# A change to a kernel

A Trainium2 kernel in raw Bass. Each change is traced through the code before it is run; then its result is given, and at the end why.

## The inputs

From the reference program:

~~~python
kernel_name = 'mk_hybrid_d1_jaxref_r8_7d905f'
~~~

The reference program's inputs, by name, type and shape:

~~~text
L0_attn_a_hidden_states: float32 [1, 1024, 256]
L0_attn_a_Wq: float32 [256, 256]
L0_attn_a_Wk: float32 [256, 256]
L0_attn_a_Wv: float32 [256, 256]
L0_attn_a_Wo: float32 [256, 256]
L0_attn_b_Wq: float32 [256, 256]
L0_attn_b_Wk: float32 [256, 256]
L0_attn_b_Wv: float32 [256, 256]
L0_attn_b_Wo: float32 [256, 256]
L0_ffn_gate_w: float32 [16, 256]
L0_ffn_w_gate: float32 [16, 256, 176]
L0_ffn_w_up: float32 [16, 256, 176]
L0_ffn_w_down: float32 [16, 176, 256]
L0_ffn_ws_gate: float32 [256, 352]
L0_ffn_ws_up: float32 [256, 352]
L0_ffn_ws_down: float32 [352, 256]
~~~

## The kernel

This version passes the check below. Parts that the changes do not touch are left out, as marked.

~~~python
import numpy as np
from contextlib import ExitStack
import concourse.bass as bass
from concourse import mybir
F32 = mybir.dt.float32
BF16 = mybir.dt.bfloat16
U32 = mybir.dt.uint32
ALU = mybir.AluOpType
ACT = mybir.ActivationFunctionType
AX = mybir.AxisListType
P = 128
S = 1024
NT = S // P
H = 256
KT = H // P
NH = 16
HD = H // NH
HH = HD // 2
LAYERS = 2
GH = 4
NG = NH // GH
PARTS = 3
NB = 6
SR = NB * HD
SA = SR + PARTS
VW = 32
HALF = 512
NQ = S // HALF
E = 16
CAP = 128
TOPK = 2
I = 176
IH = I // 2
IS = 352
IS_TILES = [(0, 128), (128, 128), (256, 96)]
EPS = 1e-5
NEG = -3.0e38
EXPERT_WORDS = KT * 2 * I + 2 * H
GROUP_WORDS = GH * S
FREED = [min(E, (g + 1) * GROUP_WORDS // EXPERT_WORDS) for g in range(NG - 1)] + [E]
STEPS = [(0, 0), (0, 1), (0, 2), (0, 3), (1, 0), (1, 4), (1, 5), (1, 6), (1, 7), (1, 1), (1, 2), (1, 3)]
NS = len(STEPS)
STEP_ENDS = {3: 0, 11: 1}
NARROW = [[] for _ in range(NT)]
WIDE = []
for t in range(NT):
    keys = (t + 1) * P
    for j in range(GH):
        if keys > HALF:
            NARROW[t].append((j, t, 0, HALF, False))
            NARROW[t].append((j, t, HALF, keys - HALF, True))
        else:
            NARROW[t].append((j, t, 0, keys, True))
        WIDE.append((j, t, 0, keys, True))
NARROWS, WIDES = sum(map(len, NARROW)), len(WIDE)
UNITS = NARROWS + (NG - 1) * WIDES
MAX_STEP = 9
def diagonal(step):
    qc, kt = step
    return kt * P >= qc * HALF
DIAGONALS = sum(diagonal(s) for s in STEPS)
def columns(step):
    qc, kt = step
    first = max(kt * P - qc * HALF, 0)
    return first, HALF - first
WORK = np.cumsum([0] + [columns(x)[1] for x in STEPS])
KEYS = np.cumsum([0] + [u[3] + P for u in WIDE] * (NG - 1))
EARLY = 8
EARLIEST = 2
def wide_until(g, s):
    knots = [(0, EARLY)] + [(i * WORK[-1] + WORK[MAX_STEP], (i + 1) * WIDES) for i in range(NG - 1)]
    keys = np.interp(g * WORK[-1] + WORK[s], [k[0] for k in knots], [KEYS[k[1]] for k in knots])
    return int(np.searchsorted(KEYS, keys - 0.5))
def wide_units(g, s):
    return range(wide_until(g, s), wide_until(g, s + 1))
def quarter(units, n):
    return units[n * len(units) // 4:(n + 1) * len(units) // 4]
def max_turns(g, s):
    return 1 + min(g + (s >= MAX_STEP), NG - 1)
ROT = NG + NG * NS * GH
def build(nc, x, wqkv, wo, gate, wgu, wdown, wsgu, wsdown, rope, out):
    ctx = ExitStack()
    with ctx:
        def sb(name, shape, dt=F32):
            return ctx.enter_context(nc.sbuf_tensor(name, shape, dt))
        def sem(name):
            return ctx.enter_context(nc.semaphore(name))
        x_sb = sb("x_sb", [P, NT, H])
        norms = sb("norms", [P, 2 * NT * H])
        xn = norms[:, 0:NT * H].rearrange("p (t d) -> p t d", t=NT)
        xnT = norms[:, NT * H:2 * NT * H].rearrange("p (k s) -> p k s", k=KT)
        oT = norms[:, :].rearrange("p (g s) -> p g s", g=NG)
        QKW, VWORDS = NG * GROUP_WORDS, NT * NH * VW
        arena = sb("arena", [P, QKW + VWORDS])
        qk_st = arena[:, 0:QKW].bitcast(BF16).rearrange("p (g b h s) -> p g b h s", g=NG, b=2, h=GH)
        v_x = arena[:, QKW:].rearrange("p (t h w) -> p t h w", t=NT, h=NH)
        GUW = KT * 2 * I
        experts = arena[:, 0:E * EXPERT_WORDS].rearrange("p (e w) -> p e w", e=E)
        wgu_sb = experts[:, :, 0:GUW].rearrange("p e (k n) -> p e k n", k=KT)
        wd_sb = experts[0:IH, :, GUW:EXPERT_WORDS].rearrange("p e (k n) -> p e k n", k=2)
        stage = sb("stage", [P, 7 * 2 * H])
        rope_a = [stage[:, 1024 * b:1024 * b + 512] for b in range(2)]
        rope_b = [stage[:, 1024 * b + 512:1024 * b + 1024] for b in range(2)]
        roped = [stage[:, 2048 + 512 * b:2560 + 512 * b] for b in range(3)]
        silu_s = [stage[:, 512 * b:512 * b + 512] for b in range(2)]
        eo = [stage[:, 1024 + 256 * b:1280 + 256 * b] for b in range(4)]
        parts_all = sb("parts_all", [P, 3 * NH * NB * HD])
        parts = parts_all[:, :].bitcast(BF16).rearrange("p (b h j d) -> p b h j d", b=3, h=2 * NH, j=NB)
        hsT = parts_all[:, 0:3 * S].rearrange("p (m s) -> p m s", m=3)
        probs_all = sb("probs", [P, 8, HALF])
        slots = probs_all[:, :, :].rearrange("p a (b d) -> p (a b) d", d=H)
# ... lines 112 to 120 left out
        before = sb("before", [P, P], BF16)
# ... lines 122 to 159 left out
        slots_dram = nc.dram_tensor("slots_dram", (E * CAP, H), F32, kind="Internal").ap()
        eo_dram = nc.dram_tensor("eo_dram", (E * CAP, H), F32, kind="Internal").ap()
        banks = ctx.enter_context(nc.psum_tensor("banks", [P, 8, HALF], F32))
        def bank(n):
            return banks[:, n, :]
        def heads(b, h):
            return qk_st[:, h // GH, b, h % GH, :]
        def chunk(c, t):
            return qk_st[0:SR, 2 * (c % 2):2 * (c % 2) + 2, c // 2, :, t * P:(t + 1) * P]
        def chunk_bank(c):
            return bank(6 + c % 2)[0:SR, :].bitcast(BF16).rearrange("p (g h s) -> p g h s", g=2, h=GH)
        def narrow_index(l, t):
            return l * UNITS + sum(len(x) for x in NARROW[:t])
        def wide_index(l, w):
            return l * UNITS + NARROWS + w
        def narrow_units(l, t):
            return list(enumerate(NARROW[t], narrow_index(l, t)))
        def use_of(l, g, s, j):
            return l * ROT + max_turns(g, s) + (g * NS + s) * GH + j
        def turn_of(l, g):
            return l * ROT if g == 0 else use_of(l, g - 1, MAX_STEP, 0) - 1
        x_loaded = [sem(f"x_loaded{t}") for t in range(NT)]
        wqkv_loaded = sem("wqkv_loaded")
        wo_loaded = sem("wo_loaded")
        rope_loaded = sem("rope_loaded")
        moe_loaded = sem("moe_loaded")
        consts_ready = sem("consts_ready")
        mask_ready = sem("mask_ready")
        zeros_ready = sem("zeros_ready")
        slots_zeroed = sem("slots_zeroed")
        moments_ready = sem("moments_ready")
        ones_loaded = sem("ones_loaded")
        rstd_ready = sem("rstd_ready")
        xn_ready = sem("xn_ready")
        xT_done = sem("xT_done")
        xnT_ready = sem("xnT_ready")
        proj_done = sem("proj_done")
        qk_done = sem("qk_done")
        rope_mul = sem("rope_mul")
        rope_sum = sem("rope_sum")
        part1_ready = sem("part1_ready")
        rest_ready = sem("rest_ready")
        part2_ready = sem("part2_ready")
        parts_ready = sem("parts_ready")
        stackT_done = sem("stackT_done")
        stackT_read_v = sem("stackT_read_v")
        stackT_read_a = sem("stackT_read_a")
        v_copied = sem("v_copied")
        v_fixed = sem("v_fixed")
        s1_done = sem("s1_done")
        s1_read = sem("s1_read")
        max_ready = sem("max_ready")
        shift_ready = sem("shift_ready")
        shift_loaded = sem("shift_loaded")
        s2_done = sem("s2_done")
        s2_read = sem("s2_read")
        masked = sem("masked")
        pv_done = sem("pv_done")
        oT_ready = sem("oT_ready")
        oback_done = sem("oback_done")
        o_ready = sem("o_ready")
        o2T_done = sem("o2T_done")
        o_T_ready = sem("o_T_ready")
        wo_done = sem("wo_done")
        attn_added = sem("attn_added")
        logits_done = sem("logits_done")
        logits_read = sem("logits_read")
        exp_in = sem("exp_in")
        exp_out = sem("exp_out")
        hot_ready = sem("hot_ready")
        rank_done = sem("rank_done")
        rank_read = sem("rank_read")
        slots_known = sem("slots_known")
        scattered = sem("scattered")
        slots_loaded = [sem(f"slots_loaded{n}") for n in range(4)]
        shared_up = sem("shared_up")
        shared_silu = sem("shared_silu")
        shared_h = sem("shared_h")
        shared_down = sem("shared_down")
        shared_added = sem("shared_added")
        expert_loaded = [sem(f"expert_loaded{e}") for e in range(E)]
        slotT_done = sem("slotT_done")
        slotT_ready = sem("slotT_ready")
        gu_done = sem("gu_done")
        silu_done = sem("silu_done")
        h_ready = sem("h_ready")
        hT_done = sem("hT_done")
        hT_ready = sem("hT_ready")
        down_done = sem("down_done")
        eo_ready = sem("eo_ready")
# ... lines 250 to 257 left out
        def _(sp):
            def load_x(t):
                sp.dma_start(x_sb[:, t, :], x[t * P:(t + 1) * P, :]).then_inc(x_loaded[t], 16)
# ... lines 261 to 275 left out
            def load_experts(l, g):
                sp.wait_ge(pv_done, (l * NG + g + 1) * NS)
                for e in range(FREED[g - 1] if g else 0, FREED[g]):
                    sp.dma_start(wgu_sb[:, e, :, :], wgu[e].rearrange("(k p) n -> p k n", p=P)).then_inc(expert_loaded[e], 16)
                    sp.dma_start(wd_sb[:, e, :, :], wdown[e].rearrange("(k p) n -> p k n", p=IH)).then_inc(expert_loaded[e], 16)
            for l in range(LAYERS):
                if l == 0:
                    sp.wait_ge(consts_ready, 1)
                else:
                    sp.wait_ge(down_done, l * E)
                for g in range(NG):
# ... lines 287 to 311 left out
        def _(pool):
            steps = [0]
            def settle(ins):
                steps[0] += 1
                ins.then_inc(pool_step, 1)
                pool.wait_ge(pool_step, steps[0])
# ... lines 318 to 333 left out
            def deviation(n, t):
                i = n * NT + t
                pool.wait_ge(moments_ready, i + 1)
                settle(nc.gpsimd.tensor_scalar(vareps[:, t:t + 1], meanvar[:, t, 1:2], EPS, None, ALU.add))
                nc.gpsimd.tensor_tensor(rstd[:, t:t + 1], vareps[:, t:t + 1], neghalf[:, 0:1], ALU.pow).then_inc(rstd_ready, 1)
            def causal(l, g, s):
                n = (l * NG + g) * NS + s
                if diagonal(STEPS[s]):
                    for pair in range(2):
                        pool.wait_ge(s2_read, use_of(l, g, s, 2 * pair + 1) + 1)
                        b = (4 * n + 2 * pair) % 8
                        blocks = probs_all[:, b:b + 2, 0:P]
                        nc.gpsimd.affine_select(out=blocks, in_=blocks, compare_op=ALU.is_ge, fill=0.0, base=0,
                                                pattern=[[0, 2], [1, P]], channel_multiplier=-1).then_inc(masked, 1)
            def split_max(l, g):
                n = l * NG + g
                pool.wait_ge(s2_read, turn_of(l, g) + 1)
                if n:
                    pool.wait_ge(shift_loaded, 16 * PARTS * n)
                settle(nc.gpsimd.tensor_copy(shift[:, 0, :], negmax[:, :]))
                settle(nc.gpsimd.tensor_tensor(negrest[:, :], negmax[:, :], shift[:, 0, :], ALU.subtract))
                settle(nc.gpsimd.tensor_copy(shift[:, 1, :], negrest[:, :]))
                nc.gpsimd.tensor_tensor(shift[:, 2, :], negrest[:, :], shift[:, 1, :], ALU.subtract).then_inc(shift_ready, 1)
            def gather(l, t):
                for k in range(TOPK):
                    nc.gpsimd.indirect_dma_start(
                        out=gathered[:, k, t, :], out_offset=None, in_=eo_dram,
                        in_offset=bass.IndirectOffsetOnAxis(ap=get_at[:, k, t:t + 1], axis=0)
                    ).then_inc(got[t], 16)
            for l in range(LAYERS):
# ... lines 364 to 378 left out
                        rest, to = roped[i % 3].rearrange("p (h d) -> p h d", d=HD), parts[:, i % 3]
                        nc.gpsimd.tensor_tensor(to[:, 0:NH, 5, :], rest[:, 0:NH], to[:, 0:NH, 1, :], ALU.subtract)
                        nc.gpsimd.tensor_tensor(to[:, NH:, 2, :], rest[:, NH:], to[:, NH:, 1, :],
                                                ALU.subtract).then_inc(parts_ready, 1)
                    if l > 0 and t + 5 < NT:
                        gather(l - 1, t + 5)
                    if t + 3 < NT:
                        deviation(2 * l, t + 3)
                nc.gpsimd.memset(v_x[:, :, :, HD + 1:VW], 0.0)
                nc.gpsimd.memset(v_x[:, :, :, HD:HD + 1], 1.0).then_inc(v_fixed, 1)
                pool.wait_ge(v_fixed, l + 1)
                split_max(l, 0)
                for g in range(NG):
                    for s in range(NS):
                        if s == MAX_STEP and g + 1 < NG:
                            split_max(l, g + 1)
                        causal(l, g, s)
                for t in range(NT):
                    deviation(2 * l + 1, t)
                pool.wait_ge(slots_known, l + 1)
                if l == 0:
                    pool.wait_ge(slots_zeroed, 16 * 8)
                else:
                    for n in range(4):
                        pool.wait_ge(slots_loaded[n], 16 * l)
                for t in range(NT):
                    for k in range(TOPK):
                        nc.gpsimd.indirect_dma_start(
                            out=slots_dram, out_offset=bass.IndirectOffsetOnAxis(ap=put_at[:, k, t:t + 1], axis=0),
                            in_=xn[:, t, :], in_offset=None, bounds_check=E * CAP - 1, oob_is_err=False
                        ).then_inc(scattered, 16)
                for n in range(4):
                    pool.wait_ge(eo_stored[n], 16 * (l + 1) * E // 4)
            for t in range(NT):
                gather(LAYERS - 1, t)
        @block.scalar
        def _(act):
            def copy_xT(n, t, b):
                act.wait_ge(xT_done, n * NT + t + 1)
                nc.scalar.copy(xnT[:, :, t * P:(t + 1) * P],
                               bank(b)[:, 0:H].rearrange("p (k s) -> p k s", k=KT)).then_inc(xnT_ready, 1)
            def copy_chunk(i, c, t):
                act.wait_ge(stackT_done, 4 * i + c + 1)
                nc.scalar.copy(chunk(c, t), chunk_bank(c)).then_inc(stackT_read_a, 1)
            def exps(l, g, s):
                n = (l * NG + g) * NS + s
                first, width = columns(STEPS[s])
                if n >= 2:
                    act.wait_ge(pv_done, n - 1)
                for j in range(GH):
                    u = use_of(l, g, s, j)
                    act.wait_ge(s2_done, u + 1)
                    nc.scalar.activation(probs_all[:, (4 * n + j) % 8, 0:width], bank(4 + u % 3)[:, 0:width],
                                         ACT.Exp, scale=HD ** -0.5).then_inc(s2_read, 1)
            def copy_oT(l, g, qc):
                end = [s for s in STEP_ENDS if STEP_ENDS[s] == qc][0]
                act.wait_ge(pv_done, (l * NG + g) * NS + end + 1)
                nc.scalar.copy(oT[:, g, qc * HALF:(qc + 1) * HALF], bank(7)).then_inc(oT_ready, 1)
            def negate_max(l, g):
                n, u = l * NG + g, turn_of(l, g)
                act.wait_ge(s2_done, u + 1)
                if n:
                    act.wait_ge(shift_ready, n)
                nc.scalar.mul(negmax[:, :], bank(4 + u % 3)[0:GH * NT, 0:P], -1.0).then_inc(s2_read, 1)
            for l in range(LAYERS):
                for t in range(2):
                    copy_xT(2 * l, t, 5)
                for t in range(NT + 2):
                    if 0 < t <= NT:
                        i = l * NT + t - 1
                        act.wait_ge(rest_ready, i + 1)
                        rest, to = roped[i % 3].rearrange("p (h j d) -> p h j d", j=1, d=HD), parts[:, i % 3]
                        nc.scalar.copy(to[:, 0:NH, 1:4:2, :], rest[:, 0:NH].to_broadcast([P, NH, 2, HD]))
                        nc.scalar.copy(to[:, NH:, 0:2, :], rest[:, NH:].to_broadcast([P, NH, 2, HD])).then_inc(part2_ready, 1)
                    if t > 1:
                        copy_chunk(l * NT + t - 2, 1, t - 2)
                    if t < NT:
                        i = l * NT + t
                        act.wait_ge(rope_sum, i + 1)
                        if i >= 3:
                            act.wait_ge(stackT_done, 4 * (i - 2))
                        whole, to = roped[i % 3].rearrange("p (h j d) -> p h j d", j=1, d=HD), parts[:, i % 3]
                        nc.scalar.copy(to[:, 0:NH, 0:5:2, :], whole[:, 0:NH].to_broadcast([P, NH, 3, HD]))
                        nc.scalar.copy(to[:, NH:, 3:6, :], whole[:, NH:].to_broadcast([P, NH, 3, HD])).then_inc(part1_ready, 1)
                    if t > 1:
                        copy_chunk(l * NT + t - 2, 3, t - 2)
                    if t < NT:
                        act.wait_ge(proj_done, l * NT + t + 1)
                        nc.scalar.copy(v_x[:, t, :, 0:HD], bank(4)[:, 0:H].rearrange("p (h d) -> p h d", h=NH)
                                       ).then_inc(v_copied, 1)
                    if t + 2 < NT:
                        copy_xT(2 * l, t + 2, 5)
                negate_max(l, 0)
                for g in range(NG):
                    for s in range(NS):
                        if s == MAX_STEP and g + 1 < NG:
                            negate_max(l, g + 1)
                        exps(l, g, s)
                        if s - 1 in STEP_ENDS:
                            copy_oT(l, g, STEP_ENDS[s - 1])
                        if s == 0 and g > 0:
                            copy_oT(l, g - 1, 1)
                copy_oT(l, NG - 1, 1)
                for t in range(NT + 5):
                    if 0 < t <= NT:
                        i = l * NT + t - 1
                        act.wait_ge(o2T_done, i + 1)
                        if i >= 2:
                            act.wait_ge(wo_done, i - 1)
                        nc.scalar.copy(o_T[:, i % 2], bank(2)[:, 0:H].rearrange("p (k s) -> p k s", k=KT)
                                       ).then_inc(o_T_ready, 1)
                    if t >= 5:
                        copy_xT(2 * l + 1, t - 5, 6 + (t - 5) % 2)
                act.wait_ge(exp_in, l + 1)
                nc.scalar.activation(ex[:, :, :], tmp[:, :, :], ACT.Exp).then_inc(exp_out, 1)
                for m in range(6):
                    i, (_, mw) = 6 * l + m, IS_TILES[m % 3]
                    act.wait_ge(shared_up, i + 1)
                    if i >= 2:
                        act.wait_ge(shared_h, i - 1)
                    nc.scalar.activation(silu_s[i % 2][0:mw, :], bank(i % 2)[0:mw, :], ACT.Silu).then_inc(shared_silu, 1)
                for e in range(E + 3):
                    if e < E:
                        i = l * E + e
                        act.wait_ge(slotT_done, i + 1)
                        if i >= 2:
                            act.wait_ge(gu_done, i - 1)
                        nc.scalar.copy(slotsT[:, i % 2], bank(4 + i % 2)[:, 0:H].rearrange("p (k s) -> p k s", k=KT)
                                       ).then_inc(slotT_ready, 1)
                    if 0 < e <= E:
# ... lines 509 to 513 left out
                    if e >= 3:
                        i = l * E + e - 3
                        act.wait_ge(down_done, i + 1)
                        if i >= 4:
                            act.wait_ge(eo_stored[i % 4], 16 * (i // 4))
                        nc.scalar.copy(eo[(e - 3) % 4], bank(6 + i % 2)[:, 0:H]).then_inc(eo_ready, 1)
        @block.vector
        def _(dve):
            steps = [0]
            def settle(ins):
                steps[0] += 1
                ins.then_inc(dve_step, 1)
                dve.wait_ge(dve_step, steps[0])
            def moments(n, t):
                if n == 0:
                    dve.wait_ge(x_loaded[t], 16)
                settle(nc.vector.bn_stats(stats[:, t, :], x_sb[:, t, :]))
                nc.vector.bn_aggr(meanvar[:, t, :], stats[:, t, :]).then_inc(moments_ready, 1)
            def normalize(n, t):
                dve.wait_ge(rstd_ready, n * NT + t + 1)
                nc.vector.tensor_scalar(xn[:, t, :], x_sb[:, t, :], meanvar[:, t, 0:1], rstd[:, t:t + 1],
                                        ALU.subtract, ALU.mult).then_inc(xn_ready, 1)
            def combine(l, t):
                dve.wait_ge(got[t], 16 * TOPK * (l + 1))
                for k in range(TOPK):
                    last = nc.vector.scalar_tensor_tensor(out=x_sb[:, t, :], in0=gathered[:, k, t, :],
                                                          scalar=topw[:, k, t:t + 1], in1=x_sb[:, t, :],
                                                          op0=ALU.mult, op1=ALU.add)
                    if k == 0:
                        settle(last)
                last.then_inc(layer_done, 1)
                dve.wait_ge(layer_done, l * NT + t + 1)
            def pass1_unit(n, b, unit, m):
                j, t, _, width, on_diagonal = unit
                dve.wait_ge(s1_done, n + 1)
                if n >= 2:
                    dve.wait_ge(s1_read, n - 1)
                scores = banks[:, b:b + 2, :].rearrange("p b n -> p (b n)")[:, 0:width] if width > HALF else bank(b)[:, 0:width]
                if on_diagonal:
                    nc.vector.tensor_tensor_reduce(
                        out=dump[:, n % 2, 0:width], in0=scores, in1=mask[:, S - width:S], scale=1.0, scalar=NEG,
                        op0=ALU.add, op1=ALU.max, accum_out=rowmax[:, m, j, t:t + 1]).then_inc(s1_read, 1)
                else:
                    nc.vector.tensor_reduce(out=rowmax_a[:, j, t - NT // 2:t - NT // 2 + 1], in_=scores,
                                            axis=AX.X, op=ALU.max).then_inc(s1_read, 1)
            def copy_chunk(i, c, t):
                dve.wait_ge(stackT_done, 4 * i + c + 1)
                nc.vector.tensor_copy(chunk(c, t), chunk_bank(c)).then_inc(stackT_read_v, 1)
            def routing(l):
                cols = [P, NT, E]
                def wide(a):
                    return a.rearrange("p (t e) -> p t e", e=1).to_broadcast(cols)
                rev = revio[:, :, :].to_broadcast(cols)
                dve.wait_ge(logits_done, (l + 1) * NT)
                settle(nc.vector.tensor_copy(lg[:, :, :], bank(3)[:, 0:NT * E].rearrange("p (t e) -> p t e", t=NT)))
                settle(nc.vector.tensor_reduce(out=s8[:, 0, :], in_=lg[:, :, :], axis=AX.X, op=ALU.max))
                nc.vector.tensor_tensor(tmp[:, :, :], lg[:, :, :], wide(s8[:, 0, :]), ALU.subtract).then_inc(exp_in, 1)
                dve.wait_ge(exp_out, l + 1)
                settle(nc.vector.tensor_reduce(out=s8[:, 0, :], in_=ex[:, :, :], axis=AX.X, op=ALU.add))
                settle(nc.vector.reciprocal(s8[:, 1, :], s8[:, 0, :]))
                settle(nc.vector.tensor_tensor(sc[:, :, :], ex[:, :, :], wide(s8[:, 1, :]), ALU.mult))
                for k in range(TOPK):
                    settle(nc.vector.tensor_reduce(out=topw[:, k, :], in_=sc[:, :, :], axis=AX.X, op=ALU.max))
                    settle(nc.vector.tensor_tensor(tmp[:, :, :], sc[:, :, :], wide(topw[:, k, :]), ALU.is_equal))
                    settle(nc.vector.tensor_tensor(tmp[:, :, :], tmp[:, :, :], rev, ALU.mult))
                    settle(nc.vector.tensor_reduce(out=key[:, k, :], in_=tmp[:, :, :], axis=AX.X, op=ALU.max))
                    settle(nc.vector.tensor_tensor(hot[:, k], rev, wide(key[:, k, :]), ALU.is_equal))
                    if k == 0:
                        settle(nc.vector.scalar_tensor_tensor(out=sc[:, :, :], in0=hot[:, k], scalar=-4.0,
                                                              in1=sc[:, :, :], op0=ALU.mult, op1=ALU.add))
                nc.vector.tensor_tensor(hot_b[:, :, :], hot[:, 0], hot[:, 1], ALU.add).then_inc(hot_ready, 1)
                dve.wait_ge(rank_done, l + 1)
                ranks = bank(2)[:, 0:NT * E].rearrange("p (t e) -> p t e", t=NT)
                for k in range(TOPK):
                    settle(nc.vector.tensor_tensor(tmp[:, :, :], ranks, hot[:, k], ALU.mult))
                    settle(nc.vector.tensor_reduce(out=rank[:, k, :], in_=tmp[:, :, :], axis=AX.X, op=ALU.add))
                nc.vector.tensor_scalar(slot0[:, :, :], key[:, :, :], -float(CAP), float(E * CAP), ALU.mult, ALU.add)
                nc.vector.tensor_scalar(slot1[:, :, :], rank[:, :, :], float(CAP), float(4 * E * CAP), ALU.is_ge, ALU.mult)
                settle(nc.vector.tensor_scalar(slot2[:, :, :], rank[:, :, :], float(CAP - 1), None, ALU.min))
                nc.vector.tensor_tensor(get_at[:, :, :], slot0[:, :, :], slot2[:, :, :], ALU.add)
                settle(nc.vector.tensor_tensor(slot1[:, :, :], slot1[:, :, :], rank[:, :, :], ALU.add))
                nc.vector.tensor_tensor(put_at[:, :, :], slot0[:, :, :], slot1[:, :, :], ALU.add).then_inc(slots_known, 1)
            for l in range(LAYERS):
                for t in range(3):
                    if l > 0:
                        combine(l - 1, t)
                    moments(2 * l, t)
                    if t < 2:
                        normalize(2 * l, t)
                if l == 0:
                    dve.wait_ge(rope_loaded, 16)
                    dve.wait_ge(mask_ready, 1)
                for t in range(NT + 3):
                    narrow = narrow_units(l, t - 3) if t >= 3 else []
                    if 0 < t <= NT:
                        i = l * NT + t - 1
                        dve.wait_ge(part1_ready, i + 1)
                        r = roped[i % 3].rearrange("p (h d) -> p h d", d=HD)
                        nc.vector.tensor_tensor(r, r, parts[:, i % 3, :, 4, :], ALU.subtract).then_inc(rest_ready, 1)
                    if t + 2 < NT:
                        normalize(2 * l, t + 2)
                    if t < NT:
                        i = l * NT + t
                        dve.wait_ge(qk_done, i + 1)
                        if i >= 2:
                            dve.wait_ge(rope_sum, i - 1)
                        qk = bank(2 + i % 2).rearrange("p (h b d) -> p h b d", h=2 * NH, b=2)
                        shape = [P, 2 * NH, 2, HH]
                        def table(m):
                            return rope_sb[:, l, t, m:m + 1, :].rearrange("p o (b d) -> p o b d", b=2).to_broadcast(shape)
                        nc.vector.tensor_tensor(rope_a[i % 2].rearrange("p (h b d) -> p h b d", h=2 * NH, b=2),
                                                qk, table(0), ALU.mult)
                        nc.vector.tensor_tensor(rope_b[i % 2].rearrange("p (h b d) -> p h b d", h=2 * NH, b=2),
                                                qk[:, :, ::-1, :], table(1), ALU.mult).then_inc(rope_mul, 1)
                    if 1 < t <= NT + 1:
                        copy_chunk(l * NT + t - 2, 0, t - 2)
                    for n, unit in quarter(narrow, 0):
                        pass1_unit(n, n % 2, unit, 0)
                    for n, unit in quarter(narrow, 1):
                        pass1_unit(n, n % 2, unit, 0)
                    if 1 < t <= NT + 1:
                        copy_chunk(l * NT + t - 2, 2, t - 2)
                    for n, unit in quarter(narrow, 2):
                        pass1_unit(n, n % 2, unit, 0)
                    if t + 3 < NT:
                        if l > 0:
                            combine(l - 1, t + 3)
                        moments(2 * l, t + 3)
                    for n, unit in quarter(narrow, 3):
                        pass1_unit(n, n % 2, unit, 0)
                dve.wait_ge(s1_read, wide_index(l, 0))
                nc.vector.tensor_tensor(rowmax[:, 0, :, NT // 2:], rowmax[:, 0, :, NT // 2:], rowmax_a[:, :, :],
                                        ALU.max).then_inc(max_ready, 1)
                for w in range((NG - 1) * WIDES):
                    g = 1 + w // WIDES
                    if w % WIDES == 0 and g > 1:
                        dve.wait_ge(s2_done, turn_of(l, g - 2) + 1)
                    n = wide_index(l, w)
                    pass1_unit(n, 2 * (n % 2), WIDE[w % WIDES], g % 2)
                for t in range(NT + 4):
                    if t < NT:
                        i = l * NT + t
                        dve.wait_ge(oback_done, i + 1)
                        o4 = bank(i % 2).rearrange("p (h w) -> p h w", h=NH)
                        settle(nc.vector.reciprocal(recip[:, i % 2, :], o4[:, :, HD]))
                        if i >= 2:
                            dve.wait_ge(o2T_done, i - 1)
                        nc.vector.tensor_tensor(o_tok[:, i % 2, :].rearrange("p (h d) -> p h d", h=NH), o4[:, :, 0:HD],
                                                recip[:, i % 2, :].rearrange("p (h d) -> p h d", d=1)
                                                .to_broadcast([P, NH, HD]), ALU.mult).then_inc(o_ready, 1)
                    if 3 <= t < NT + 3:
                        i = l * NT + t - 3
                        dve.wait_ge(wo_done, i + 1)
                        nc.vector.tensor_tensor(x_sb[:, t - 3, :], x_sb[:, t - 3, :], bank(4 + i % 2)[:, 0:H],
                                                ALU.add).then_inc(attn_added, 1)
                        dve.wait_ge(attn_added, i + 1)
                        moments(2 * l + 1, t - 3)
                    if t >= 4:
                        normalize(2 * l + 1, t - 4)
                routing(l)
                for m in range(6):
                    i, (m0, mw) = 6 * l + m, IS_TILES[m % 3]
                    dve.wait_ge(shared_silu, i + 1)
                    nc.vector.tensor_tensor(hsT[0:mw, m % 3, (m // 3) * HALF:(m // 3 + 1) * HALF],
                                            silu_s[i % 2][0:mw, :], bank(4 + i % 2)[0:mw, :], ALU.mult).then_inc(shared_h, 1)
                for t in range(NT):
                    i = l * NT + t
                    dve.wait_ge(shared_down, i + 1)
                    nc.vector.tensor_tensor(x_sb[:, t, :], x_sb[:, t, :], bank(6 + i % 2)[:, 0:H],
                                            ALU.add).then_inc(shared_added, 1)
                for e in range(1, E + 2):
                    if e <= E:
                        i = l * E + e - 1
                        dve.wait_ge(silu_done, i + 1)
                        if i >= 2:
                            dve.wait_ge(hT_done, i - 1)
                        nc.vector.tensor_tensor(h_e[:, i % 2, :], silu_e[:, i % 2, :], bank(i % 2)[:, I:2 * I],
                                                ALU.mult).then_inc(h_ready, 1)
                    if e >= 2:
                        i = l * E + e - 2
                        dve.wait_ge(hT_done, i + 1)
                        if i >= 2:
                            dve.wait_ge(down_done, i - 1)
                        nc.vector.tensor_copy(hT_e[:, i % 2], bank(2 + i % 2)[0:IH, 0:2 * P]
                                              .rearrange("p (k s) -> p k s", k=2)).then_inc(hT_ready, 1)
                dve.wait_ge(shared_added, (l + 1) * NT)
            for t in range(NT):
                combine(LAYERS - 1, t)
        @block.tensor
        def _(pe):
            def transposes_xn(n, t, b, copied):
                pe.wait_ge(xn_ready, n * NT + t + 1)
                if copied:
                    pe.wait_ge(xnT_ready, copied)
                for k in range(KT):
                    last = nc.tensor.transpose(bank(b)[:, k * P:(k + 1) * P], xn[:, t, k * P:(k + 1) * P], ident[:, :])
                last.then_inc(xT_done, 1)
            def pass1_unit(l, g, n, b, unit):
                j, t, first, width, _ = unit
                pe.wait_ge(stackT_read_v, 2 * (l * NT + t + 1))
                pe.wait_ge(stackT_read_a, 2 * (l * NT + t + 1))
                if n >= 2:
                    pe.wait_ge(s1_read, n - 1)
                for c in range(0, width, HALF):
                    w = min(HALF, width - c)
                    last = nc.tensor.matmul(bank(b + c // HALF)[:, 0:w], heads(0, g * GH + j)[0:SR, t * P:(t + 1) * P],
                                            heads(1, g * GH + j)[0:SR, first + c:first + c + w], start=True, stop=True)
                last.then_inc(s1_done, 1)
            def turn_max(l, g):
                u = turn_of(l, g)
                if g == 0:
                    pe.wait_ge(max_ready, l + 1)
                else:
                    pe.wait_ge(s1_read, wide_index(l, g * WIDES))
                if u >= 3:
                    pe.wait_ge(s2_read, u - 2)
                nc.tensor.transpose(bank(4 + u % 3)[0:GH * NT, 0:P], rowmax[:, g % 2].rearrange("p h t -> p (h t)"),
                                    ident[:, :]).then_inc(s2_done, 1)
            def wide_unit(l, w):
                n = wide_index(l, w)
                pass1_unit(l, 1 + w // WIDES, n, 2 * (n % 2), WIDE[w % WIDES])
            def pass2(l, g, s, j):
                qc, kt = STEPS[s]
                first, width = columns(STEPS[s])
                u, h, q0 = use_of(l, g, s, j), g * GH + j, qc * HALF + first
                if u >= 3:
                    pe.wait_ge(s2_read, u - 2)
                nc.tensor.matmul(bank(4 + u % 3)[:, 0:width], heads(1, h)[0:SA, kt * P:(kt + 1) * P],
                                 heads(0, h)[0:SA, q0:q0 + width], start=True, stop=True).then_inc(s2_done, 1)
            def products_v(l, g, s):
                qc, kt = STEPS[s]
                first, width = columns(STEPS[s])
                n = (l * NG + g) * NS + s
                starts, ends = kt == 0, s in STEP_ENDS
                if starts and n > 0:
                    pe.wait_ge(oT_ready, (l * NG + g) * NQ + qc)
                pe.wait_ge(s2_read, use_of(l, g, s, GH - 1) + 1)
                if diagonal(STEPS[s]):
                    pe.wait_ge(masked, 2 * ((l * NG + g) * DIAGONALS + sum(diagonal(x) for x in STEPS[:s + 1])))
                for j in range(GH):
                    last = nc.tensor.matmul(bank(7)[VW * j:VW * (j + 1), first:first + width],
                                            v_x[:, kt, g * GH + j, :], probs_all[:, (4 * n + j) % 8, 0:width],
                                            start=starts, stop=ends)
                last.then_inc(pv_done, 1)
            def transposes_chunk(i, c):
                earlier = 2 * i + c // 2
                if earlier:
                    pe.wait_ge(stackT_read_a if c % 2 else stackT_read_v, earlier)
                for h in range(8):
                    last = nc.tensor.transpose(bank(6 + c % 2)[0:SR, :].bitcast(BF16)[:, h * P:(h + 1) * P],
                                               parts[:, i % 3, 8 * c + h].rearrange("p j d -> p (j d)"), ident_b[:, :])
                last.then_inc(stackT_done, 1)
            def back(l, t):
                i = l * NT + t
                if i >= 2:
                    pe.wait_ge(o_ready, i - 1)
                for g in range(NG):
                    last = nc.tensor.transpose(bank(i % 2)[:, g * P:(g + 1) * P], oT[:, g, t * P:(t + 1) * P], ident[:, :])
                last.then_inc(oback_done, 1)
            def o_transposes(l, t):
                i = l * NT + t
                pe.wait_ge(o_ready, i + 1)
                if i >= 1:
                    pe.wait_ge(o_T_ready, i)
                for k in range(KT):
                    last = nc.tensor.transpose(bank(2)[:, k * P:(k + 1) * P], o_tok[:, i % 2, k * P:(k + 1) * P],
                                               ident[:, :])
                last.then_inc(o2T_done, 1)
            def o_product(l, t):
                i = l * NT + t
                pe.wait_ge(o_T_ready, i + 1)
                if i >= 2:
                    pe.wait_ge(attn_added, i - 1)
                for k in range(KT):
                    last = nc.tensor.matmul(bank(4 + i % 2)[:, 0:H], o_T[:, i % 2, k, :], wo_sb[:, l, k, :],
                                            start=(k == 0), stop=(k == KT - 1))
                last.then_inc(wo_done, 1)
            pe.wait_ge(consts_ready, 1)
            for l in range(LAYERS):
                if l > 0:
                    pe.wait_ge(eo_ready, l * E)
                for t in range(2):
                    transposes_xn(2 * l, t, 5, 2 * l * NT + t)
                pe.wait_ge(wqkv_loaded, 16 * (l + 1))
                for t in range(NT + 3):
                    narrow = narrow_units(l, t - 3) if t >= 3 else []
                    if t < NT:
                        i = l * NT + t
                        pe.wait_ge(xnT_ready, 2 * l * NT + t + 1)
                        if i >= 2:
                            pe.wait_ge(rope_mul, i - 1)
# ... lines 805 to 837 left out
                turn_max(l, 0)
                for w in range(EARLIEST, EARLY):
                    wide_unit(l, w)
                pe.wait_ge(v_fixed, l + 1)
# ... lines 842 to 877 left out
                def shared_product(m):
                    i, (m0, mw) = 6 * l + m, IS_TILES[m % 3]
                    if i >= 2:
                        pe.wait_ge(shared_h, i - 1)
                    for b, off in ((0, 0), (4, IS)):
                        for k in range(KT):
                            last = nc.tensor.matmul(bank(b + i % 2)[0:mw, :], wsgu_sb[:, k, off + m0:off + m0 + mw],
                                                    xnT[:, k, (m // 3) * HALF:(m // 3 + 1) * HALF],
                                                    start=(k == 0), stop=(k == KT - 1))
                    last.then_inc(shared_up, 1)
# ... lines 888 to 951 left out
def rope_tables():
    inv_freq = (1.0 / 10000.0 ** (np.arange(0, HD, 2, dtype=np.float32) / HD)).astype(np.float32)
    freqs = np.einsum("i,j->ij", np.arange(S, dtype=np.float32), inv_freq)
    cos, sin = np.cos(freqs).astype(np.float32), np.sin(freqs).astype(np.float32)
    rows = []
    for a, b in ((cos, sin), (sin, cos)):
        rows.append(np.stack([np.concatenate([a, a], 1), np.concatenate([-b, b], 1)], 1))
    table = np.stack(rows)
    return np.ascontiguousarray(table.reshape(LAYERS, NT, P, 2, HD).transpose(2, 0, 1, 3, 4))
def kernel(**inputs):
# ... lines 962 to 966 left out
    def qkv(which):
        return _np.concatenate([a[f"L0_attn_{which}_W{m}"].T for m in "qkv"], axis=1)
# ... lines 969 to 981 left out
    for name, value in arrays.items():
        feeds[f"{name}_dram"] = _np.ascontiguousarray(value)
        args.append(nc.dram_tensor(f"{name}_dram", value.shape, _mybir.dt.from_np(value.dtype), kind="ExternalInput").ap())
    args.append(nc.dram_tensor("out_dram", (S, H), _mybir.dt.float32, kind="ExternalOutput").ap())
# ... lines 986 to 989 left out
~~~

## The check

Each version is built for the chip and then run in the instruction-level simulator with its race detector on. The run must end, and the outputs must be finite and agree with the reference within bounds. A version can fail by a data race, a semaphore race, a deadlock, NaN or inf, wrong values, a read of memory that it has not written, or a refusal by the build. The simulator fills memory that was never written with NaN and refuses most reads of bytes that still belong to an earlier tile. The race detector takes semaphore waits and drains, with what follows from them, as order. Queue order serves between TensorE's matmuls and transposes, except in the row-tile case below; on another engine it does not order a compute instruction's write after an earlier compute instruction's read, whatever the distance. It also counts as data races, when nothing orders them, two engines on one PSUM bank and 32-partition quadrant, reads included; two matmuls from different row tiles of one tiling mode into one bank and quadrant; and two Pool instructions in which different Q7 cores both read or both write the same 16 partitions, the cores being counted from each operand's start partition. A wait on an engine's compute instruction covers its earlier compute instructions. Most reads of SBUF or PSUM bytes last written under another tensor's name are refused, padding included.

## Change 1, to the kernel above

~~~diff
--- before.py
+++ after.py
@@ -54,6 +54,7 @@
         WIDE.append((j, t, 0, keys, True))
 NARROWS, WIDES = sum(map(len, NARROW)), len(WIDE)
 UNITS = NARROWS + (NG - 1) * WIDES
+DVE_CHUNKS = 6
 MAX_STEP = 9
 def diagonal(step):
     qc, kt = step
@@ -65,7 +66,7 @@
     return first, HALF - first
 WORK = np.cumsum([0] + [columns(x)[1] for x in STEPS])
 KEYS = np.cumsum([0] + [u[3] + P for u in WIDE] * (NG - 1))
-EARLY = 8
+EARLY = 16
 EARLIEST = 2
 def wide_until(g, s):
     knots = [(0, EARLY)] + [(i * WORK[-1] + WORK[MAX_STEP], (i + 1) * WIDES) for i in range(NG - 1)]
@@ -202,8 +203,7 @@
         part2_ready = sem("part2_ready")
         parts_ready = sem("parts_ready")
         stackT_done = sem("stackT_done")
-        stackT_read_v = sem("stackT_read_v")
-        stackT_read_a = sem("stackT_read_a")
+        stackT_read = [sem("stackT_read_even"), sem("stackT_read_odd")]
         v_copied = sem("v_copied")
         v_fixed = sem("v_fixed")
         s1_done = sem("s1_done")
@@ -419,7 +419,7 @@
                                bank(b)[:, 0:H].rearrange("p (k s) -> p k s", k=KT)).then_inc(xnT_ready, 1)
             def copy_chunk(i, c, t):
                 act.wait_ge(stackT_done, 4 * i + c + 1)
-                nc.scalar.copy(chunk(c, t), chunk_bank(c)).then_inc(stackT_read_a, 1)
+                nc.scalar.copy(chunk(c, t), chunk_bank(c)).then_inc(stackT_read[c % 2], 1)
             def exps(l, g, s):
                 n = (l * NG + g) * NS + s
                 first, width = columns(STEPS[s])
@@ -451,6 +451,8 @@
                         nc.scalar.copy(to[:, 0:NH, 1:4:2, :], rest[:, 0:NH].to_broadcast([P, NH, 2, HD]))
                         nc.scalar.copy(to[:, NH:, 0:2, :], rest[:, NH:].to_broadcast([P, NH, 2, HD])).then_inc(part2_ready, 1)
                     if t > 1:
+                        if t - 2 >= DVE_CHUNKS:
+                            copy_chunk(l * NT + t - 2, 0, t - 2)
                         copy_chunk(l * NT + t - 2, 1, t - 2)
                     if t < NT:
                         i = l * NT + t
@@ -461,6 +463,8 @@
                         nc.scalar.copy(to[:, 0:NH, 0:5:2, :], whole[:, 0:NH].to_broadcast([P, NH, 3, HD]))
                         nc.scalar.copy(to[:, NH:, 3:6, :], whole[:, NH:].to_broadcast([P, NH, 3, HD])).then_inc(part1_ready, 1)
                     if t > 1:
+                        if t - 2 >= DVE_CHUNKS:
+                            copy_chunk(l * NT + t - 2, 2, t - 2)
                         copy_chunk(l * NT + t - 2, 3, t - 2)
                     if t < NT:
                         act.wait_ge(proj_done, l * NT + t + 1)
@@ -558,7 +562,7 @@
                                             axis=AX.X, op=ALU.max).then_inc(s1_read, 1)
             def copy_chunk(i, c, t):
                 dve.wait_ge(stackT_done, 4 * i + c + 1)
-                nc.vector.tensor_copy(chunk(c, t), chunk_bank(c)).then_inc(stackT_read_v, 1)
+                nc.vector.tensor_copy(chunk(c, t), chunk_bank(c)).then_inc(stackT_read[0], 1)
             def routing(l):
                 cols = [P, NT, E]
                 def wide(a):
@@ -625,13 +629,13 @@
                                                 qk, table(0), ALU.mult)
                         nc.vector.tensor_tensor(rope_b[i % 2].rearrange("p (h b d) -> p h b d", h=2 * NH, b=2),
                                                 qk[:, :, ::-1, :], table(1), ALU.mult).then_inc(rope_mul, 1)
-                    if 1 < t <= NT + 1:
+                    if 1 < t < DVE_CHUNKS + 2:
                         copy_chunk(l * NT + t - 2, 0, t - 2)
                     for n, unit in quarter(narrow, 0):
                         pass1_unit(n, n % 2, unit, 0)
                     for n, unit in quarter(narrow, 1):
                         pass1_unit(n, n % 2, unit, 0)
-                    if 1 < t <= NT + 1:
+                    if 1 < t < DVE_CHUNKS + 2:
                         copy_chunk(l * NT + t - 2, 2, t - 2)
                     for n, unit in quarter(narrow, 2):
                         pass1_unit(n, n % 2, unit, 0)
@@ -710,8 +714,8 @@
                 last.then_inc(xT_done, 1)
             def pass1_unit(l, g, n, b, unit):
                 j, t, first, width, _ = unit
-                pe.wait_ge(stackT_read_v, 2 * (l * NT + t + 1))
-                pe.wait_ge(stackT_read_a, 2 * (l * NT + t + 1))
+                for half in range(2):
+                    pe.wait_ge(stackT_read[half], 2 * (l * NT + t + 1))
                 if n >= 2:
                     pe.wait_ge(s1_read, n - 1)
                 for c in range(0, width, HALF):
@@ -758,7 +762,7 @@
             def transposes_chunk(i, c):
                 earlier = 2 * i + c // 2
                 if earlier:
-                    pe.wait_ge(stackT_read_a if c % 2 else stackT_read_v, earlier)
+                    pe.wait_ge(stackT_read[c % 2], earlier)
                 for h in range(8):
                     last = nc.tensor.transpose(bank(6 + c % 2)[0:SR, :].bitcast(BF16)[:, h * P:(h + 1) * P],
                                                parts[:, i % 3, 8 * c + h].rearrange("p j d -> p (j d)"), ident_b[:, :])
~~~

### Trace

1. The diff, hunk by hunk.
 - New constant `DVE_CHUNKS = 6`.
 - `EARLY` goes from 8 to 16. It feeds `wide_until` and `range(EARLIEST, EARLY)` on PE, hence banks 0-3, `s1_done` and `s1_read`.
 - `stackT_read_v` and `stackT_read_a` become `stackT_read[0]` and `[1]`, chosen by chunk parity. The semaphore count is unchanged.
 - ACT `copy_chunk` increments `stackT_read[c % 2]`. ACT also copies chunks 0 and 2 when `t - 2 >= 6`, reading bank 6.
 - DVE `copy_chunk` increments `stackT_read[0]` and runs for `1 < t < 8`, tiles 0 to 5.
 - PE waits in `pass1_unit` and `transposes_chunk` use the new names.

2. Coverage of chunks. DVE has t = 2..7, giving tiles 0..5 with chunks 0 and 2. ACT loops `range(NT + 2)`, so t = 8 and 9 give tiles 6 and 7 with chunks 0, 1, 2, 3. Tiles 0..5 still get chunks 1 and 3 from ACT. Every (tile, chunk) pair is copied once per layer. Counts per layer: even 12 + 4 = 16, odd 16. `2 * (l * NT + t + 1)` at t = 7 is 16 for l = 0 and 32 for l = 1, which matches.

3. Can two different increments of `stackT_read[0]` meet one wait, now that DVE and ACT both raise it? At the handover, DVE copies (5, 2) and brings the count to 12. PE `transposes_chunk(6, 0)` has `earlier = 12` and waits for it. Its last transpose brings `stackT_done` to 25. ACT `copy_chunk(6, 0)` waits for 4*6+0+1 = 25 and only then raises the count to 13. `transposes_chunk(6, 2)` waits for 13, `stackT_done` reaches 27, and ACT raises to 14.
 - First trip: (0, 0) has no wait, DVE raises to 1, and (0, 2) waits for 1.
 - Back to DVE: ACT's (7, 2) makes 16, `transposes_chunk(8, 0)` waits for 16, `stackT_done` reaches 33, and DVE raises to 17.
 Each increment follows the previous one through a PE wait and a `stackT_done` wait, so the n-th increment is always the same instruction.

4. Is bank 6 safe with a new reader? `chunk_bank(0)` and `chunk_bank(2)` are both bank 6, and `chunk_bank(1)` and `(3)` are bank 7. PE writes bank 6 for (7, 0) after the even count is 14, which is ACT's (6, 2) read. DVE's last read of bank 6, (5, 2), precedes PE's transposes for (6, 0), hence ACT's read too. ACT and DVE never overlap there. The Trainium skill's PSUM page asks for a guard per bank and quadrant on any two engines, and this chain gives it. The next users of bank 6 are `pass2` scores. They come after a narrow unit with t = 7, which waits for even 16 and odd 16. The guard holds.

5. Is the new ACT operand legal? Source is PSUM bf16, 96 partitions, and destination is SBUF bf16. The PSUM page allows ScalarE reads of any dtype at its element size. ACT already copies chunk 1 with the same shape from bank 7. The destination `chunk(0, t)` is rows 0:96 of groups 0 and 1, query half, and chunk 2 is the key half. The shift rows start at 96, so they are disjoint.

6. Who reads those destination bytes? PE `pass1_unit` for tile 7 waits for both halves. In layer 1 the arena held expert weights read by PE. ACT's wait on `stackT_done` for i = 14 and 15 follows those PE matmuls in TensorE order. Expert DMAs were themselves awaited before use, though the lines of that wait are left out. No new unordered access appears.

7. Can ACT block itself? At t = 8 ACT waits `rest_ready` for tile 7, which DVE gives at its own t = 8 after `part1_ready` 8, issued by ACT at t = 7. Then come waits for `stackT_done` 25, 26, 27, 28. PE (6, 0) needs even 12 (DVE t = 7), (6, 1) needs odd 12 (ACT t = 7), (6, 2) needs 13 and (6, 3) needs odd 13, both given just before by ACT. No `part1` or v copy remains at t >= 8. DVE at t = 8 only loses its two copies and their waits. PE lines 805 to 837 are left out, but `4 * i + c + 1` requires chunks in order 0..3, the order ACT now uses. No cycle is found.

8. `EARLY = 16`: do the unit ranges join? `NG` = 4 and `WIDES` = 32, so knots are (0, 16), (`WORK[9]`, 32), (then 64, 96). `wide_until(0, 0)` searches for `KEYS[16] - 0.5` and returns 16. The explicit loop covers 2..15, and `wide_units(0, 0)` starts at 16. `wide_until(0, 9)` is 32. The rest of the curve is unchanged and ends at 96. Units 0 and 1 are issued in left-out lines, as before. `quarter` slices a range of any length.

9. Do eight more early units deadlock? PE order is `turn_max(l, 0)`, then units 2..15, then `v_fixed`. `turn_max` needs `max_ready`, which DVE gives after the narrow units and before the wide loop. Unit n waits for `s1_read` n-1, and DVE frees it from `s1_done` and its own earlier `s1_read`. DVE's first other wait is at w = 32, on `s2_done` of turn 0, already issued. ACT's `negate_max` and Pool's `split_max` do not wait for these units. The queue drains.

10. Could the early units disturb other data? Banks 0-1 and 2-3 alternate, while the turn uses bank 4 + u % 3, bank 4 for l = 0 and bank 5 for l = 1 (u = 196). Maxima of g = 1 go to `rowmax[:, 1]`, while turn 0 reads `rowmax[:, 0]`, overwritten only from w = 32 behind its wait. Keys and queries of group 1 were written under step 6's waits. Expert loads into group 1 start at `pv_done` 2*`NS`, after `turn_max(l, 1)` has needed all 32 units. Nothing is exposed.

11. Did a removed DVE instruction carry an order for others? The DVE copies of tiles 6 and 7 signalled only `stackT_read_v`. Bank 4's v data, read by ACT at t = 7, precedes ACT's odd increments at t = 8 and 9, which PE awaits before the turn writes bank 4. That order survives.

12. Weighing. No fault emerges. The riskiest new access is ACT's read of bank 6 with the shared even semaphore. It is closed by `act.wait_ge(stackT_done, 4 * i + c + 1)` together with `pe.wait_ge(stackT_read[c % 2], earlier)`. The remaining doubt lies in the left-out PE lines. The forecast is that the version passes.

Verdict before the run: it passes the check (chance of passing: 92 in 100).

### Result

The version passed the check.

## Why change 1 passed

A near version read memory that it had not written, or went out of bounds:

~~~text
RuntimeError: Attempt to read data for psum tensor banks (id: 1) accessed memory that's uninitialized
~~~

From that version to this one:

~~~diff
--- before.py
+++ after.py
@@ -715,6 +715,6 @@
             def pass1_unit(l, g, n, b, unit):
                 j, t, first, width, _ = unit
-                for b in range(2):
-                    pe.wait_ge(stackT_read[b], 2 * (l * NT + t + 1))
+                for half in range(2):
+                    pe.wait_ge(stackT_read[half], 2 * (l * NT + t + 1))
                 if n >= 2:
                     pe.wait_ge(s1_read, n - 1)
~~~

`pass1_unit(l, g, n, b, unit)` on PE takes the bank as `b` and uses it after its waits in `bank(b + c // HALF)[:, 0:w]`. The rewritten waits run `for half in range(2):`, so `b` survives. The near version wrote `for b in range(2):`. A Python loop variable rebinds the parameter, so after it `b` is 1 for every unit. Narrow units then all write bank 1, while DVE still reads bank `n % 2`. The first unit, n = 0, has DVE reading bank 0, which no printed line writes earlier. The message names `banks` but not the access, so that pair is likely. The rule comes from the code (Python name binding) and the message (unwritten PSUM refused).

The other exposed place is the shared even semaphore at the handover. PE waits for even count 12 before the transposes of (6, 0), which bring `stackT_done` to 25. ACT waits for 25 before raising the count to 13. Each increment is thus ordered after the previous one through `pe.wait_ge(stackT_read[c % 2], earlier)` and `act.wait_ge(stackT_done, 4 * i + c + 1)`. The same chain keeps DVE's and ACT's bank 6 reads apart. This rests on the code and, for the bank, the Trainium skill's PSUM page.

On a chip. No chip run of this version is shown, and a pass in the simulator leaves that open.

The trace in hindsight. The forecast was right. Step 3, with step 4, decided it: the shared even semaphore and bank 6 are ordered across the handover. Recounted: 12, 25, 13, 27, 14 and 16, 33, 17 hold, as do `ROT` = 196 and `WIDES` = 32. The trace never checked that the new loop in PE's `pass1_unit` leaves the parameter `b` alone; step 1 recorded only new names there, and step 10 took banks 0-1 and 2-3 as given. Steps 6, 7 and 8 leaned partly on left-out lines (the expert wait, the PE issue order, units 0 and 1). The pass settles those doubts for the simulator only.

To carry over. When single waits are rewritten as a loop inside a helper, check that the loop variable does not reuse a parameter, such as a bank number, that later lines still read. When two engines come to share one counting semaphore, follow each increment across the handover through the waits between them.
